# Moving the per-pair logit product out of `b_ps` into the spare columns of the attention output PSUM tensor, with the evacuation, the head-merge transpose and the matching waits rearranged

A Trainium2 kernel in raw Bass, reviewed for correctness before it was run.

## The reference

~~~python
import numpy as np
import jax
import jax.numpy as jnp
def _softmax(x, axis=-1):
    return jax.nn.softmax(x, axis=axis)
def _gelu(x):
    return jax.nn.gelu(x, approximate=True)
def _silu(x):
    return jax.nn.silu(x)
def _sigmoid(x):
    return jax.nn.sigmoid(x)
def _layernorm(x, axis=-1, eps=1e-05):
    m = jnp.mean(x, axis=axis, keepdims=True)
    v = jnp.var(x, axis=axis, keepdims=True)
    return (x - m) / jnp.sqrt(v + eps)
def _scatter_add(tgt, idx, src, axis=0):
    return tgt.at[idx].add(src)
def _segment_sum(src, seg, n):
    return jax.ops.segment_sum(src, seg, n)
kernel_name = 'mk_flamingo_gated_d1_seqx_r8_5a0d71'
def setup_inputs(seed: int=0):
    np.random.seed(seed)
    _w = jnp.asarray
    def _rec_inputs():
        import jax
        import jax.numpy as jnp
        _rk = jax.random.key(seed)
        x = 7.22e-05 + 1 * jax.random.normal(jax.random.fold_in(_rk, 1), (32, 64, 512), jnp.float32)
        _lenS = 64 - jax.random.randint(jax.random.fold_in(_rk, 7), (32,), 0, max(1, 64 // 4) + 1, jnp.int32)
        _lenS2 = 64 - jax.random.randint(jax.random.fold_in(_rk, 8), (32,), 0, max(1, 64 // 4) + 1, jnp.int32)
        _ctx_4096P = jax.random.normal(jax.random.fold_in(_rk, 11), (32, 16, 512), jnp.float32)
        _ctx_4096c = jax.random.dirichlet(jax.random.fold_in(_rk, 511), 0.3 * jnp.ones((16,), jnp.float32), (32, 64))
        _ctx_4096t = jnp.einsum('bsk,bkd->bsd', _ctx_4096c, _ctx_4096P)
        _ctx_4096t = _ctx_4096t * jax.lax.rsqrt(jnp.mean(jnp.square(_ctx_4096t)) + 1e-12) * 0.953939
        ctx_4096 = 4.13588e-05 + 0.999923 * (_ctx_4096t + 0.3 * jax.random.normal(jax.random.fold_in(_rk, 611), (32, 64, 512), jnp.float32))
        _g = jax.random.normal(jax.random.fold_in(_rk, 9001), (2, 1), jnp.float32)
        _g = jnp.sign(_g) * jnp.maximum(jnp.abs(_g), 1.0) + (_g == 0) * 1.0
        g_xattn = _g[0]
        g_ffn = _g[1]
        return (x, ctx_4096, g_xattn, g_ffn)
    x, ctx_4096, g_xattn, g_ffn = _rec_inputs()
    def _L0_xattn_setup():
        import jax, jax.numpy as jnp
        import numpy as np
        HEADS = 8
        WINDOW = 16
        def _pointwise(W, b, t):
            return jnp.einsum('oc,bct->bot', W, t) + b[None, :, None]
        key = jax.random.key(seed)
        ks = jax.random.split(key, 10)
        B, C, T = (4, 64, 512)
        s = 0.02
        return {'x': jax.random.normal(ks[0], (B, C, T), jnp.float32), 'cond': jax.random.normal(ks[1], (B, C, T), jnp.float32), 'Wq': jax.random.normal(ks[2], (C, C), jnp.float32) * s, 'bq': jnp.zeros((C,), jnp.float32), 'Wk': jax.random.normal(ks[3], (C, C), jnp.float32) * s, 'bk': jnp.zeros((C,), jnp.float32), 'Wv': jax.random.normal(ks[4], (C, C), jnp.float32) * s, 'bv': jnp.zeros((C,), jnp.float32), 'Wo': jax.random.normal(ks[5], (C, C), jnp.float32) * s, 'bo': jnp.zeros((C,), jnp.float32)}
    _L0_xattn_all = _L0_xattn_setup()
    _L0_xattn_in = {k: v for k, v in _L0_xattn_all.items() if k in ('Wq', 'bq', 'Wk', 'bk', 'Wv', 'bv', 'Wo', 'bo')}
    del _L0_xattn_all
    def _L0_ffn_setup():
        import jax, jax.numpy as jnp
        import numpy as np
        N_STREAMS = 4
        DIM = 128
        SINKHORN_ITERS = 50
        SINKHORN_TAU = 0.1
        RMS_EPS = 1.1920929e-07
        def sinkhorn_log(logits, num_iters=SINKHORN_ITERS, tau=SINKHORN_TAU):
            Z = logits / tau
            u0 = jnp.zeros(Z.shape[:-1], Z.dtype)
            v0 = jnp.zeros_like(u0)
            def step(carry, _):
                u, v = carry
                u = -jax.nn.logsumexp(Z + v[..., None, :], axis=-1)
                v = -jax.nn.logsumexp(Z + u[..., :, None], axis=-2)
                return ((u, v), None)
            (u, v), _ = jax.lax.scan(step, (u0, v0), None, length=num_iters)
            return jnp.exp(Z + u[..., :, None] + v[..., None, :])
        key = jax.random.key(seed)
        ks = jax.random.split(key, 6)
        B, T = (4, 256)
        n, C = (N_STREAMS, DIM)
        wd = n * C
        x = jax.random.normal(ks[0], (B, T, wd), dtype=jnp.float32)
        W_res = 0.01 * jax.random.normal(ks[1], (n * n, wd), dtype=jnp.float32)
        W_pre = 0.01 * jax.random.normal(ks[2], (n, wd), dtype=jnp.float32)
        W_post = 0.01 * jax.random.normal(ks[3], (n, wd), dtype=jnp.float32)
        H_res_base = jnp.full((n, n), -0.5, dtype=jnp.float32)
        H_res_base = H_res_base.at[jnp.arange(n), jnp.arange(n)].set(0.0)
        H_pre_base = jnp.zeros((n,), dtype=jnp.float32).at[0].set(1.0)
        H_post_base = jnp.zeros((n,), dtype=jnp.float32)
        gate = jnp.array([5.0], dtype=jnp.float32)
        W_branch = 1.0 / np.sqrt(C) * jax.random.normal(ks[4], (C, C), dtype=jnp.float32)
        return {'x': x, 'W_res': W_res, 'W_pre': W_pre, 'W_post': W_post, 'H_res_base': H_res_base, 'H_pre_base': H_pre_base, 'H_post_base': H_post_base, 'gate': gate, 'W_branch': W_branch}
    _L0_ffn_all = _L0_ffn_setup()
    _L0_ffn_in = {k: v for k, v in _L0_ffn_all.items() if k in ('W_res', 'W_pre', 'W_post', 'H_res_base', 'H_pre_base', 'H_post_base', 'gate', 'W_branch')}
    del _L0_ffn_all
    return {'x': x, 'ctx_4096': ctx_4096, 'g_xattn': g_xattn, 'g_ffn': g_ffn, 'L0_xattn_Wq': _L0_xattn_in['Wq'], 'L0_xattn_bq': _L0_xattn_in['bq'], 'L0_xattn_Wk': _L0_xattn_in['Wk'], 'L0_xattn_bk': _L0_xattn_in['bk'], 'L0_xattn_Wv': _L0_xattn_in['Wv'], 'L0_xattn_bv': _L0_xattn_in['bv'], 'L0_xattn_Wo': _L0_xattn_in['Wo'], 'L0_xattn_bo': _L0_xattn_in['bo'], 'L0_ffn_W_res': _L0_ffn_in['W_res'], 'L0_ffn_W_pre': _L0_ffn_in['W_pre'], 'L0_ffn_W_post': _L0_ffn_in['W_post'], 'L0_ffn_H_res_base': _L0_ffn_in['H_res_base'], 'L0_ffn_H_pre_base': _L0_ffn_in['H_pre_base'], 'L0_ffn_H_post_base': _L0_ffn_in['H_post_base'], 'L0_ffn_gate': _L0_ffn_in['gate'], 'L0_ffn_W_branch': _L0_ffn_in['W_branch']}
def reference(x, ctx_4096, g_xattn, g_ffn, L0_xattn_Wq, L0_xattn_bq, L0_xattn_Wk, L0_xattn_bk, L0_xattn_Wv, L0_xattn_bv, L0_xattn_Wo, L0_xattn_bo, L0_ffn_W_res, L0_ffn_W_pre, L0_ffn_W_post, L0_ffn_H_res_base, L0_ffn_H_pre_base, L0_ffn_H_post_base, L0_ffn_gate, L0_ffn_W_branch):
    import jax
    import jax.numpy as jnp
    def _L0_xattn_ref(x, cond, Wq, bq, Wk, bk, Wv, bv, Wo, bo):
        import jax, jax.numpy as jnp
        import numpy as np
        HEADS = 8
        WINDOW = 16
        def _pointwise(W, b, t):
            return jnp.einsum('oc,bct->bot', W, t) + b[None, :, None]
        B, C, T = x.shape
        H, W = (HEADS, WINDOW)
        hd = C // H
        scale = hd ** (-0.5)
        pad_left = W // 2
        pad_right = W - pad_left - 1
        q = _pointwise(Wq, bq, x)
        k = _pointwise(Wk, bk, cond)
        v = _pointwise(Wv, bv, cond)
        k = jnp.pad(k, ((0, 0), (0, 0), (pad_left, pad_right)))
        v = jnp.pad(v, ((0, 0), (0, 0), (pad_left, pad_right)))
        idx = jnp.arange(T)[:, None] + jnp.arange(W)[None, :]
        k_win = k[:, :, idx].reshape(B, H, hd, T, W)
        v_win = v[:, :, idx].reshape(B, H, hd, T, W)
        qh = q.reshape(B, H, hd, T)
        dots = jnp.einsum('bhdt,bhdtw->bhtw', qh, k_win) * scale
        attn = jax.nn.softmax(dots, axis=-1)
        out = jnp.einsum('bhtw,bhdtw->bhdt', attn, v_win)
        out = out.reshape(B, C, T)
        return _pointwise(Wo, bo, out)
    def _L0_ffn_ref(x, W_res, W_pre, W_post, H_res_base, H_pre_base, H_post_base, gate, W_branch):
        import jax, jax.numpy as jnp
        import numpy as np
        N_STREAMS = 4
        DIM = 128
        SINKHORN_ITERS = 50
        SINKHORN_TAU = 0.1
        RMS_EPS = 1.1920929e-07
        def sinkhorn_log(logits, num_iters=SINKHORN_ITERS, tau=SINKHORN_TAU):
            Z = logits / tau
            u0 = jnp.zeros(Z.shape[:-1], Z.dtype)
            v0 = jnp.zeros_like(u0)
            def step(carry, _):
                u, v = carry
                u = -jax.nn.logsumexp(Z + v[..., None, :], axis=-1)
                v = -jax.nn.logsumexp(Z + u[..., :, None], axis=-2)
                return ((u, v), None)
            (u, v), _ = jax.lax.scan(step, (u0, v0), None, length=num_iters)
            return jnp.exp(Z + u[..., :, None] + v[..., None, :])
        B, T, nC = x.shape
        n = N_STREAMS
        C = nC // n
        x_norm = x * jax.lax.rsqrt(jnp.mean(x * x, axis=-1, keepdims=True) + RMS_EPS)
        H_res_logits = (x_norm @ W_res.T).reshape(B, T, n, n) + H_res_base
        H_pre_logits = x_norm @ W_pre.T + H_pre_base
        H_post_logits = x_norm @ W_post.T + H_post_base
        H_res = sinkhorn_log(H_res_logits)
        H_pre = jax.nn.softmax(H_pre_logits, axis=-1)
        H_post = jax.nn.softmax(H_post_logits, axis=-1)
        g = jax.nn.sigmoid(gate)[0]
        I = jnp.eye(n, dtype=H_res.dtype)
        H_res = (1.0 - g) * I + g * H_res
        x_streams = x.reshape(B, T, n, C)
        x_pre = jnp.einsum('btnc,btn->btc', x_streams, H_pre)
        y = x_pre @ W_branch
        x_mixed = jnp.einsum('btij,btjc->btic', H_res, x_streams)
        y_distributed = jnp.einsum('btc,btn->btnc', y, H_post)
        return (x_mixed + y_distributed).reshape(B, T, nC)
    x = x + jnp.tanh(g_xattn[0]) * _L0_xattn_ref(_layernorm(x, axis=-1), ctx_4096, L0_xattn_Wq, L0_xattn_bq, L0_xattn_Wk, L0_xattn_bk, L0_xattn_Wv, L0_xattn_bv, L0_xattn_Wo, L0_xattn_bo)
    x = x + jnp.tanh(g_ffn[0]) * _L0_ffn_ref(_layernorm(x, axis=-1), L0_ffn_W_res, L0_ffn_W_pre, L0_ffn_W_post, L0_ffn_H_res_base, L0_ffn_H_pre_base, L0_ffn_H_post_base, L0_ffn_gate, L0_ffn_W_branch)
    return x
_drawn_inputs = setup_inputs
def setup_inputs(seed=0):
    import zlib
    import numpy as np
    out = dict(_drawn_inputs(seed))
    spreads = {'L0_xattn_bq': (0.0, 0.8),
     'L0_xattn_bk': (0.0, 2.0),
     'L0_xattn_bv': (0.0, 0.642),
     'L0_xattn_bo': (0.0, 0.1),
     'L0_ffn_H_post_base': (0.0, 0.335)}
    factors = {'ctx_4096': 8.0, 'L0_xattn_Wq': 8.0, 'L0_xattn_Wk': 8.0, 'L0_xattn_Wv': 8.0}
    for name, (base, spread) in spreads.items():
        noise = np.random.default_rng([zlib.crc32(name.encode()), seed]).standard_normal(out[name].shape)
        drawn = base * np.exp(spread * noise) if base else spread * noise
        out[name] = jnp.asarray(drawn.astype(out[name].dtype))
    for name, factor in factors.items():
        out[name] = (out[name] * factor).astype(out[name].dtype)
    return out
~~~

## The kernel before

This version passed the check below.

Parts that the change does not touch are left out, as marked.

~~~python
from contextlib import ExitStack
import numpy as np
import concourse.bass as bass
from concourse import mybir
F32 = mybir.dt.float32
BF16 = mybir.dt.bfloat16
ALU = mybir.AluOpType
ACT = mybir.ActivationFunctionType
AX = mybir.AxisListType
P = 128
B, C, T = 32, 64, 512
HEADS, WINDOW = 8, 16
HD = C // HEADS
SCALE = float(HD) ** -0.5
PAD = WINDOW // 2
U, V = 4, 4
TB = 32
NTB = T // TB
KW = 48
NBLK = NTB + 1
TP = NBLK * TB
VW = TB + 1
PAIRS = B // 2
GT = 4
NG = NTB // GT
GROUPS = PAIRS * NG
NS, DIM = 4, 128
NTOK = B * C
TILES = NTOK * NS // P
QT = P // TB
NLOG = NS * NS + 2 * NS
NG1 = NS + 1
ITERS = 50
TAU = 0.1
LN_EPS = 1e-5
RMS_EPS = 1.1920929e-07
NEG = -1e30
LIFT = 2.0 ** 100
LN_LIFT = 100 * float(np.log(2.0))
C_BQ, C_BK, C_BV, C_BO, C_GX, C_GF, C_GATE, C_BASE = 0, 1, 2, 3, 4, 5, 6, 7
NSMALL = C_BASE + NLOG
K_ID, K_MASK, K_TOK, K_HEAD = 0, P, P + KW, 2 * P + KW
NCONST = K_HEAD + V
NPICK = NS * P + 2 * (NS - 1)
HALVES = 2 * (ITERS - 1)
STREAMS = 3
UNROLL = 7
assert (ITERS - 1) % UNROLL == 0
class Step:
# ... lines 50 to 62 left out
    def uses(self):
        return self.i * (self.per // 2) + (self.c // 2 + 1)
class Group:
    def __init__(self, step, g):
        self.step, self.g = step.at(g // NG), g % NG
    def at(self, off):
        return Group(self.step, self.g + off)
    def exists(self):
        return self.step.exists()
    @property
    def n(self):
        return self.step.i * (2 * NG) + (self.step.c * NG + self.g)
    @property
    def b(self):
        return self.g % 2
def build(nc, x, ctxin, small, consts, pick_rows, w4, wl, wb, out, xn_dram):
    with ExitStack() as ctx:
        def sb(name, shape, dt=F32):
            return ctx.enter_context(nc.sbuf_tensor(name, shape, dt))
        def pb(name, shape):
            return ctx.enter_context(nc.psum_tensor(name, shape, F32))
        def sem(name):
            return ctx.enter_context(nc.semaphore(name))
# ... lines 86 to 90 left out
        w4_sb = sb("w4_sb", [P, 4, P])
        wl_sb = sb("wl_sb", [P, NS, NLOG])
        wb_sb = sb("wb_sb", [P, DIM])
        ident = consts_sb[:, K_ID:K_ID + P]
# ... lines 95 to 105 left out
        k_bd = [sb(f"k_bd{b}", [P, V, TP]) for b in range(2)]
        v_t = [sb(f"v_t{b}", [P, NBLK, VW]) for b in range(2)]
        v_bd = [sb(f"v_bd{b}", [P, U, NBLK, VW]) for b in range(2)]
        stats1 = sb("stats1", [P, 6])
        mv1 = [sb(f"mv1_{b}", [P, 2]) for b in range(2)]
        ln1 = [sb(f"ln1_{b}", [P, 4]) for b in range(2)]
        negmax = [sb(f"negmax{b}", [P, GT * V]) for b in range(2)]
        prob = [sb(f"prob{b}", [P, GT * V, 2 * TB]) for b in range(2)]
        prob_t = [sb(f"prob_t{b}", [P, 2, GT, P]) for b in range(2)]
        den = [sb(f"den{b}", [P, GT, U]) for b in range(2)]
        rden = [sb(f"rden{b}", [P, GT, U]) for b in range(2)]
        o_t = [sb(f"o_t{b}", [P, NTB * U, HD]) for b in range(2)]
        o_c = [sb(f"o_c{b}", [P, T]) for b in range(2)]
        x2 = [sb(f"x2_{b}", [P, T]) for b in range(2)]
        stats2 = sb("stats2", [P, 6])
        mv2 = [sb(f"mv2_{b}", [P, 2]) for b in range(2)]
        ln2 = [sb(f"ln2_{b}", [P, 4]) for b in range(2)]
        xn2 = [sb(f"xn2_{b}", [P, T]) for b in range(2)]
        mv_all = sb("mv_all", [P, PAIRS, 2])
        xr = [sb(f"xr{b}", [P, QT, DIM]) for b in range(2)]
        xr_all = sb("xr_all", [P, PAIRS, QT * DIM])
        xr_t = [sb(f"xr_t{b}", [P, QT * P]) for b in range(2)]
        z_all = sb("z_all", [P, PAIRS, QT * DIM])
        logit = sb("logit", [P, PAIRS, NLOG])
        s_ps = [pb(f"s_ps{b}", [P, 2, 512]) for b in range(2)]
        o_ps = pb("o_ps", [P, GT, 256])
        a_ps = pb("a_ps", [P, 512])
        b_ps = pb("b_ps", [P, 512])
        NZERO = 13
        small_ld, w_ld, const_ld, wf_ld = (sem(s) for s in ("small_ld", "w_ld", "const_ld", "wf_ld"))
        zeroed, cleared, const_rdy, gain_rdy, settled = (
            sem(s) for s in ("zeroed", "cleared", "const_rdy", "gain_rdy", "settled"))
        act_g, vec_g = sem("act_g"), sem("vec_g")
        x_ld, c_ld, r_ld, xr_ld = sem2("x_ld"), sem2("c_ld"), sem2("r_ld"), sem2("xr_ld")
        vx, xn_st = sem2("vx"), sem2("xn_st")
        st1_raw, st1, ln1_a, y1, nw1, xn_rdy = (sem(s) for s in ("st1_raw", "st1", "ln1_a", "y1", "nw1", "xn_rdy"))
        q_mm, k_mm, v_mm, q_ev, k_ev, v_ev, vt = (sem(s) for s in ("q_mm", "k_mm", "v_mm", "q_ev", "k_ev", "v_ev", "vt"))
        sc, mx, sub, ex, tr, pv, dn, rd, ov, nrm = (
            sem(s) for s in ("sc", "mx", "sub", "ex", "tr", "pv", "dn", "rd", "ov", "nrm"))
        oc, wo, xres, x2_rdy = sem("oc"), sem("wo"), sem("xres"), sem("x2_rdy")
        st2_raw, st2, mvc, ln2_a, y2, nw2, xn2_rdy = (
            sem(s) for s in ("st2_raw", "st2", "mvc", "ln2_a", "y2", "nw2", "xn2_rdy"))
        xt_mm, xt_ev, l_mm, l_ev, z_mm, z_ev = (sem(s) for s in ("xt_mm", "xt_ev", "l_mm", "l_ev", "z_mm", "z_ev"))
        def settle(eng):
            eng.sem_inc(settled, 1)
        def run_pairs(eng, program, after_first=lambda: None, before_last=lambda: None):
            program(Step(-1, 0))
# ... lines 153 to 164 left out
            program(Step(PAIRS // 2 + 1, 0))
        def row(t, s):
            return t[:, bass.ds(s.p, 1), :].rearrange("p a n -> p (a n)")
        x_pair = x.rearrange("(q b) c t -> q (b c) t", b=2)
        ctx_pair = ctxin.rearrange("(q b) c t -> q (b c) t", b=2)
        xn_pair = xn_dram.rearrange("(q r) n -> q r n", r=P)
        xn_tile = xn_dram.rearrange("(q t r) (j n) -> q (r j) t n", t=QT, r=TB, j=NS)
        def pick(ap, s):
            return ap[bass.ds(s.p, 1)].rearrange("a r n -> (a r) n")
        def pick_tile(ap, s):
            return ap[bass.ds(s.p, 1)].rearrange("a r t n -> (a r) t n")
        hbd = [sb(f"hbd{b}", [P, QT, TB, NS]) for b in range(2)]
        gbd = [sb(f"gbd{b}", [P, QT, TB, NS]) for b in range(2)]
        h_tok = sb("h_tok", [P, PAIRS, NS, NS])
        g_tok = sb("g_tok", [P, PAIRS, NS, NG1])
        h_row = sb("h_row", [P, QT, PAIRS, NS])
        g_row = sb("g_row", [P, QT, PAIRS, NG1])
        tok = sb("tok", [P, 8, PAIRS])
        gates = sb("gates", [P, PAIRS, 2, NS])
# ... lines 184 to 204 left out
        def flat(t):
            return t[:].rearrange("p a b -> p (a b)") if len(t.shape) == 3 else t[:].rearrange("p a b c -> p (a b c)")
        out_rows = out.rearrange("b c n -> (b c) n").rearrange("(q t r) (j n) -> q (r j) t n", t=QT, r=TB, j=NS)
        m_ps = [s_ps[0][:, 0, :], s_ps[1][:, 0, :], s_ps[0][:, 1, :], s_ps[1][:, 1, :]]
        h_bd = hbd + gbd
        tok_mask = consts_sb[:, K_TOK:K_TOK + P].rearrange("p (t i) -> p t i", i=NS).unsqueeze(1)\
            .broadcast_to([P, QT, TB, NS])
        def run_mix(eng, program, per=2):
            for c in range(per):
# ... lines 214 to 219 left out
        def own_token(t, s):
            return of_pair(t, s, slice(0, NS)).unsqueeze(2).broadcast_to([P, QT, TB, NS])
        def tiles(t):
            return t.rearrange("p (t n) -> p t n", t=QT)
        def refine_and_apply(eng, s, mv, ln, step, src, dst, done):
            var, y, t = mv[:, 1:2], ln[:, 1:2], ln[:, 2:3]
# ... lines 226 to 241 left out
        with nc.Block() as block:
            @block.sync
            def _(sp):
# ... lines 245 to 254 left out
                load_ctx(Step(0, 1))
                sp.dma_start(wl_sb[:], wl).then_inc(wf_ld, 16)
                sp.dma_start(wb_sb[:], wb).then_inc(wf_ld, 16)
                sp.dma_start(pick_sb[:], pick_rows).then_inc(pick_ld, 16)
                def pair(s):
                    s2, s1, m1, m2 = s.at(2), s.at(1), s.at(-1), s.at(-2)
                    if s2.exists() and s.exists():
                        sp.wait_ge(xn_rdy, s.p + 1)
# ... lines 263 to 265 left out
                        load_ctx(s2)
                    if m1.exists():
                        if m1.at(-2).exists():
                            sp.wait_ge(x2_rdy, m1.p - 1)
                        sp.dma_start(x_res[m1.b][:], pick(x_pair, m1)).then_inc(r_ld[m1.b], 16)
                    if m2.exists():
                        sp.wait_ge(xn2_rdy, m2.p + 1)
# ... lines 273 to 279 left out
                    if s1.exists():
                        sp.wait_ge(vt, s1.p + 1)
                        settle(sp)
                        last = Group(s1.at(-2), NG - 1)
                        if s1.fixed and s1.p == 0:
                            sp.wait_ge(cleared, 3)
# ... lines 286 to 291 left out
                for k in range(4):
                    q = slice(k * PAIRS // 4, (k + 1) * PAIRS // 4)
                    sp.dma_start(xr_all[:, q].rearrange("p q (t n) -> p q t n", t=QT),
                                 xn_tile[q].rearrange("q p t n -> p q t n")).then_inc(xr_all_ld, 16)
                def store(s):
                    sp.wait_ge(out_rdy, s.p + 1)
                    settle(sp)
                    sp.dma_start(pick_tile(out_rows, s), tiles(row(z_all, s))).then_inc(out_st, 16)
                run_mix(sp, store)
                sp.wait_ge(out_st, 16 * PAIRS)
            @block.tensor
            def _(pe):
                pe.wait_ge(w_ld, 16)
                def scores(n):
# ... lines 306 to 315 left out
                    for h in range(2):
# ... lines 317 to 319 left out
                        for e in range(2):
                            tb = n.g * GT + 2 * h + e
                            t0 = tb * TB
                            mm = pe.matmul(s_ps[n.b][:, h, e * V * KW:(e + 1) * V * KW],
                                           q_bd[s.b][:, tb].rearrange("p u t -> p (u t)"),
                                           k_bd[s.b][:, :, t0:t0 + KW], start=False, stop=(e == 1), skip_group_check=True)
                    mm.then_inc(sc, 1)
                def values(n):
                    s = n.step
# ... lines 329 to 331 left out
                    if n.at(-1).exists():
                        pe.wait_ge(ov, n.n)
                    for e in range(GT):
                        for k in range(2):
                            mm = pe.matmul(o_ps[:, e, 0:U * VW], prob_t[n.b][:, k, e, :],
                                           v_bd[s.b][:, :, n.g * GT + e + k, :], start=(k == 0), stop=(k == 1))
                    mm.then_inc(pv, 1)
                def rows_transposed(m, s1):
                    pe.wait_ge(xr_ld[m.b], m.uses * 16)
                    if s1.exists():
                        pe.wait_ge(v_ev, s1.p + 1)
                    else:
                        pe.wait_ge(z_ev, m.p)
                    for t in range(QT):
                        mm = pe.transpose(a_ps[:, t * P:(t + 1) * P], xr[m.b][:, t, :], ident)
                    mm.then_inc(xt_mm, 1)
                def logits(m):
                    if m.fixed and m.p == 0:
                        pe.wait_ge(wf_ld, 32)
                    pe.wait_ge(xt_ev, m.p + 1)
                    if m.at(1).exists():
                        pe.wait_ge(x2_rdy, m.p + 2)
                    else:
                        pe.wait_ge(l_ev, m.p)
                    for j in range(NS):
                        mm = pe.matmul(b_ps[:, 0:NLOG], xr_t[m.b][:, j:QT * P:NS], wl_sb[:, j, :],
                                       start=(j == 0), stop=(j == NS - 1))
                    mm.then_inc(l_mm, 1)
                def branch(m, s1):
                    if s1.exists():
                        pe.wait_ge(q_ev, s1.p + 1)
                    for t in range(QT):
                        mm = pe.matmul(a_ps[:, t * DIM:(t + 1) * DIM], xr_t[m.b][:, t * P:(t + 1) * P], wb_sb[:],
                                       start=True, stop=True)
                    mm.then_inc(z_mm, 1)
                def pair(s):
                    s1, m1, m2, m3 = s.at(1), s.at(-1), s.at(-2), s.at(-3)
                    for g in range(NG):
                        n = Group(s, g)
                        if n.exists():
                            scores(n)
                        if n.at(-2).exists():
                            values(n.at(-2))
                        if g == 3 and m2.exists():
                            rows_transposed(m2, s1)
                        if g == 0 and s1.exists():
                            pe.wait_ge(xn_rdy, s1.p + 1)
                            if m3.exists():
                                pe.wait_ge(xt_ev, m3.p + 1)
                            elif s.exists():
                                pe.wait_ge(v_ev, s.p + 1)
                            pe.matmul(a_ps[:], w4_sb[:, 0, :], xn[s1.b][:], start=True, stop=True).then_inc(q_mm, 1)
                        if g == 0 and m3.exists():
                            logits(m3)
                        if g == 1 and s1.exists():
                            pe.wait_ge(c_ld[s1.b], s1.uses * 16)
                            if m3.exists():
                                pe.wait_ge(l_ev, m3.p + 1)
                            elif m2.exists():
                                pe.wait_ge(x2_rdy, m2.p + 1)
                            elif s.exists():
                                pe.wait_ge(k_ev, s.p + 1)
                            pe.matmul(b_ps[:], w4_sb[:, 1, :], ctx_in[s1.b][:], start=True, stop=True).then_inc(k_mm, 1)
                        if g == 1 and m3.exists():
                            branch(m3, s1)
                        if g == 2 and s1.exists():
                            if m3.exists():
                                pe.wait_ge(z_ev, m3.p + 1)
                            else:
                                pe.wait_ge(q_ev, s1.p + 1)
                            pe.matmul(a_ps[:], w4_sb[:, 2, :], ctx_in[s1.b][:], start=True, stop=True).then_inc(v_mm, 1)
                        if g == 3 and m1.exists():
                            pe.wait_ge(oc, m1.p + 1)
                            if s1.exists():
                                pe.wait_ge(k_ev, s1.p + 1)
                            else:
                                pe.wait_ge(l_ev, m3.p + 1)
                            pe.matmul(b_ps[:], w4_sb[:, 3, :], o_c[m1.b][:], start=True, stop=True).then_inc(wo, 1)
                run_pairs(pe, pair)
                pe.wait_ge(sub, GROUPS)
                pe.wait_ge(z_ev, PAIRS)
                def to_rows(src, n, dst, done):
                    for t in range(QT):
                        for j in range(NS):
                            c0 = t * P + NS - 1 - j
                            mm = pe.matmul(dst[:, t * PAIRS * n:(t + 1) * PAIRS * n].rearrange("p (a k) -> p a k", k=n),
                                           pick_sb[:, c0:c0 + P], src[:, :, j, :], start=(j == 0), stop=(j == NS - 1))
                    mm.then_inc(done, 1)
                def branch_mixed(s):
                    pe.wait_ge(g_rdy, s.p + 1)
                    if s.at(-2).exists():
                        pe.wait_ge(gz_ev, s.p - 1)
                    for t in range(QT):
                        mm = pe.matmul(m_ps[s.b][:, t * DIM:(t + 1) * DIM], gbd[s.b][:, t].rearrange("p a i -> p (a i)"),
                                       row(z_all, s)[:, t * DIM:(t + 1) * DIM], start=True, stop=True)
                    mm.then_inc(gz_mm, 1)
                def rows_mixed(s):
                    pe.wait_ge(h_rdy[s.b], s.uses)
                    if s.at(-4).exists():
                        pe.wait_ge(out_rdy, s.p - 3)
                    for t in range(QT):
                        mm = pe.matmul(m_ps[s.c % 4][:, t * DIM:(t + 1) * DIM],
                                       h_bd[s.c % 4][:, t].rearrange("p a i -> p (a i)"),
                                       row(xr_all, s)[:, t * DIM:(t + 1) * DIM], start=True, stop=True)
                    mm.then_inc(hx_mm, 1)
                pe.wait_ge(pick_ld, 16)
                pe.wait_ge(vec_b, VB["g"])
                to_rows(g_tok, NG1, a_ps, g_mv)
                run_mix(pe, branch_mixed)
                pe.wait_ge(vec_b, VB["h"])
                to_rows(h_tok, NS, b_ps, h_mv)
                pe.wait_ge(gz_ev, PAIRS)
                pe.wait_ge(xr_all_ld, 16 * 4)
                run_mix(pe, rows_mixed, 4)
            @block.vector
            def _(v):
# ... lines 448 to 453 left out
                for t in v_t:
                    v.memset(t[:, :, TB:VW], 1.0).then_inc(zeroed, 1)
                for t in prob:
                    v.memset(t[:, :, KW:2 * TB], 0.0).then_inc(zeroed, 1)
# ... lines 458 to 464 left out
                    v.reciprocal(gains[:, 7:8], gains[:, 6:7]).then_inc(vec_g, 1)
                    v.wait_ge(vec_g, 2)
                    v.tensor_tensor(gains[:, 4:5], gains[:, 7:8], gains[:, 1:2], ALU.mult).then_inc(vec_g, 1)
                    v.wait_ge(vec_g, 3)
                    v.tensor_tensor(gains[:, 5:6], gains[:, 1:2], gains[:, 4:5], ALU.subtract).then_inc(gain_rdy, 1)
                    v.wait_ge(small_ld, 16)
                    v.tensor_tensor(gains[:, 3:4], gains[:, 0:1], small_sb[:, C_BO:C_BO + 1],
                                    ALU.mult).then_inc(gain_rdy, 1)
                    v.tensor_tensor(bk_head[:], head_mask, small_sb[:, C_BK:C_BK + 1].broadcast_to([P, V]),
                                    ALU.mult).then_inc(gain_rdy, 1)
                    v.wait_ge(gain_rdy, 3)
                    v.wait_ge(zeroed, NZERO)
                    for t in (v_bd[0], q_bd[1], v_bd[1]):
                        v.memset(t[:], 0.0).then_inc(cleared, 1)
                def pair(s):
                    s2, s1, m1, m2, m3 = s.at(2), s.at(1), s.at(-1), s.at(-2), s.at(-3)
                    for g in range(NG):
                        n = Group(s, g)
                        if g == 3 and s2.fixed and s2.p == 0:
                            normalise_input(v, s2)
                        if n.exists():
                            scores = s_ps[n.b][:, :, 0:2 * V * KW].rearrange("p h (a k) -> p h a k", k=KW)
                            v.wait_ge(sc, n.n + 1)
                            v.tensor_reduce(negmax[n.b][:].rearrange("p (h a) -> p h a", h=2), scores,
                                            AX.X, ALU.max, negate=True).then_inc(mx, 1)
                            v.wait_ge(mx, n.n + 1)
                            if n.at(-2).exists():
                                v.wait_ge(tr, n.n - 1)
                            v.tensor_tensor(prob[n.b][:, :, 0:KW].rearrange("p (h a) k -> p h a k", h=2), scores,
                                            negmax[n.b][:].rearrange("p (h a) -> p h a", h=2).unsqueeze(3)
                                            .broadcast_to([P, 2, 2 * V, KW]), ALU.add).then_inc(sub, 1)
                        if g == 1 and m2.exists():
                            v.wait_ge(y2, m2.p + 1)
                            if m2.at(-2).exists():
                                v.wait_ge(xn_st[m2.b], (m2.uses - 1) * 16)
                            refine_and_apply(v, m2, mv2[m2.b], ln2[m2.b], nw2, x2[m2.b][:], xn2[m2.b][:], xn2_rdy)
                        if n.at(-3).exists():
                            m = n.at(-3)
                            v.wait_ge(dn, m.n + 1)
                            if m.at(-2).exists():
                                v.wait_ge(nrm, m.n - 1)
                            v.reciprocal(rden[m.b][:], den[m.b][:]).then_inc(rd, 1)
                        if n.at(-1).exists():
                            m = n.at(-1)
                            v.wait_ge(ex, m.n + 1)
                            if m.at(-2).exists():
                                v.wait_ge(pv, m.n - 1)
                            v.transpose(prob_t[m.b][:].rearrange("p k e (a t) -> p k (e a) t", t=TB),
                                        prob[m.b][:].rearrange("p a (k s) -> p k a s", k=2)).then_inc(tr, 1)
                        if g == 3 and m1.exists():
                            v.wait_ge(nrm, m1.p * NG + NG)
                            if m1.at(-2).exists():
                                v.wait_ge(wo, m1.p - 1)
                            v.transpose(o_c[m1.b][:], o_t[m1.b][:].rearrange("p a d -> p (a d)")).then_inc(oc, 1)
                        if g == 2 and s2.exists():
                            v.wait_ge(x_ld[s2.b], s2.uses * 16)
                            if s.at(1).exists():
                                v.wait_ge(st1, s2.p)
                            v.bn_stats(stats1[:], x_in[s2.b][:]).then_inc(st1_raw, 1)
                            v.wait_ge(st1_raw, s2.p + 1)
                            if s.exists():
                                v.wait_ge(xn_rdy, s.p + 1)
                            settle(v)
                            v.bn_aggr(mv1[s2.b][:], stats1[:]).then_inc(st1, 1)
                        if g == 3 and s1.exists():
                            v.wait_ge(v_ev, s1.p + 1)
                            if m1.exists():
                                v.wait_ge(vx[s1.b], (s1.uses - 1) * 16 * U)
                            v.transpose(v_t[s1.b][:, :, 0:TB], v_sb[s1.b][:].rearrange("p (a t) -> p a t", t=TB))\
                                .then_inc(vt, 1)
                        if g == 0 and m2.exists():
                            v.wait_ge(wo, m2.p + 1)
                            v.wait_ge(xres, m2.p + 1)
                            if m2.at(-2).exists():
                                v.wait_ge(xn2_rdy, m2.p - 1)
                            v.scalar_tensor_tensor(x2[m2.b][:], b_ps[:], gains[:, 0:1], x_res[m2.b][:],
                                                   ALU.mult, ALU.add).then_inc(x2_rdy, 1)
                            v.wait_ge(x2_rdy, m2.p + 1)
                            if m3.exists():
                                v.wait_ge(mvc, m2.p)
                            v.bn_stats(stats2[:], x2[m2.b][:]).then_inc(st2_raw, 1)
                            v.wait_ge(st2_raw, m2.p + 1)
                            settle(v)
                            v.bn_aggr(mv2[m2.b][:], stats2[:]).then_inc(st2, 1)
                            v.wait_ge(st2, m2.p + 1)
                            v.tensor_copy(row(mv_all, m2), mv2[m2.b][:]).then_inc(mvc, 1)
                        if g == 0 and m3.exists():
                            v.wait_ge(l_mm, m3.p + 1)
                            v.tensor_copy(row(logit, m3), b_ps[:, 0:NLOG]).then_inc(l_ev, 1)
                n = [0]
                def link(ins, name=None):
                    n[0] += 1
                    ins.then_inc(vec_b, 1)
                    v.wait_ge(vec_b, n[0])
                    assert name is None or VB[name] == n[0], (name, n[0])
                def newton(arg, dst):
                    y, t, w = tok[:, 1, :], tok[:, 0, :], tok[:, 2, :]
                    link(v.tensor_tensor(t, arg, y, ALU.mult))
                    link(v.tensor_tensor(w, t, y, ALU.mult))
                    link(v.tensor_scalar(t, w, -0.5, 1.5, ALU.mult, ALU.add))
                    link(v.tensor_tensor(dst, t, y, ALU.mult))
                rstd, rrms, std, diag, w = (tok[:, k, :] for k in (3, 4, 5, 6, 7))
                var, mean = mv_all[:, :, 1], mv_all[:, :, 0]
                def deviations():
                    v.wait_ge(act_b, 2)
                    link(v.tensor_scalar(w, var, LN_EPS, None, ALU.add))
                    newton(w, rstd)
                    link(v.tensor_tensor(std, w, rstd, ALU.mult))
                    link(v.tensor_scalar(diag, std, gains[:, 5:6], None, ALU.add))
# ... lines 574 to 578 left out
                run_pairs(v, pair, clear, deviations)
                v.wait_ge(l_ev, PAIRS)
                link(v.tensor_tensor(logit[:], logit[:], rrms.unsqueeze(2).broadcast_to([P, PAIRS, NLOG]), ALU.mult))
                link(v.tensor_tensor(logit[:], logit[:], small_sb[:, C_BASE:C_BASE + NLOG].unsqueeze(1)
                                     .broadcast_to([P, PAIRS, NLOG]), ALU.add))
                zl = logit[:, :, 0:NS * NS].rearrange("p a (i j) -> p a i j", i=NS)
                link(v.tensor_reduce(sums[:], zl, AX.X, ALU.max))
                link(v.tensor_tensor(m4[:], zl, over_j(sums, whole), ALU.subtract), "z_sub")
                gl = logit[:, :, NS * NS:].rearrange("p a (k n) -> p a k n", k=2)
                gate_shape = [P, PAIRS, 2, NS]
                link(v.tensor_reduce(gates_m[:, 0], gl, AX.X, ALU.max))
# ... lines 590 to 648 left out
                def rows_out(s):
                    v.wait_ge(hx_mm, s.p + 1)
                    v.wait_ge(y_rdy, s.p + 1)
                    v.tensor_tensor(row(z_all, s), m_ps[s.c % 4], row(z_all, s), ALU.add).then_inc(out_rdy, 1)
                def mix_pair(s):
                    if s.b == 0:
# ... lines 655 to 663 left out
            def _(a):
# ... lines 665 to 669 left out
                def pair(s):
                    s2, s1, m2, m3 = s.at(2), s.at(1), s.at(-2), s.at(-3)
                    for g in range(NG):
                        n = Group(s, g)
                        if g == 1 and s1.exists():
                            a.wait_ge(q_mm, s1.p + 1)
                            if s1.fixed and s1.p < 2:
                                a.wait_ge(cleared if s1.p else zeroed, 3 if s1.p else NZERO)
                            if s1.at(-2).exists():
                                a.wait_ge(sc, s1.at(-1).p * NG)
                            for u in range(U):
                                r = slice(TB * u, TB * u + TB)
# ... lines 682 to 684 left out
                            ins.then_inc(q_ev, 1)
                        if g == 2 and m3.exists():
                            a.wait_ge(z_mm, m3.p + 1)
                            a.copy(row(z_all, m3), a_ps[:]).then_inc(z_ev, 1)
                        if g == 2 and s1.exists():
                            a.wait_ge(k_mm, s1.p + 1)
# ... lines 691 to 693 left out
                            for h in range(V):
                                ins = a.activation(k_bd[s1.b][:, h, PAD:PAD + T], b_ps[:], ACT.Identity,
                                                   scale=head_mask[:, h:h + 1], bias=bk_head[:, h:h + 1])
                            ins.then_inc(k_ev, 1)
                        if g == 3 and s1.exists():
                            a.wait_ge(v_mm, s1.p + 1)
                            if s1.at(-2).exists():
                                a.wait_ge(vt, s1.p - 1)
                            a.activation(v_sb[s1.b][:, PAD:PAD + T], a_ps[:], ACT.Identity,
                                         bias=small_sb[:, C_BV:C_BV + 1]).then_inc(v_ev, 1)
                        if g == 3 and s2.exists():
                            a.wait_ge(st1, s2.p + 1)
                            if s.exists():
                                a.wait_ge(xn_rdy, s.p + 1)
                            a.activation(ln1[s2.b][:, 0:1], mv1[s2.b][:, 1:2], ACT.Ln, bias=LN_EPS).then_inc(ln1_a, 1)
                            a.wait_ge(ln1_a, s2.p + 1)
                            a.activation(ln1[s2.b][:, 1:2], ln1[s2.b][:, 0:1], ACT.Exp, scale=-0.5).then_inc(y1, 1)
                        if g == 3 and m2.exists():
                            a.wait_ge(xt_mm, m2.p + 1)
                            if m2.at(-2).exists():
                                a.wait_ge(z_mm, m2.p - 1)
                            a.copy(xr_t[m2.b][:], a_ps[:]).then_inc(xt_ev, 1)
                        if n.exists():
                            a.wait_ge(sub, n.n + 1)
                            a.activation(prob[n.b][:, :, 0:KW], prob[n.b][:, :, 0:KW], ACT.Exp, scale=SCALE).then_inc(ex, 1)
                        if n.at(-2).exists():
                            m = n.at(-2)
                            a.wait_ge(pv, m.n + 1)
                            if m.at(-2).exists():
                                a.wait_ge(rd, m.n - 1)
                            o_all = o_ps[:, :, 0:U * VW].rearrange("p e (u w) -> p e u w", w=VW)
                            a.copy(den[m.b][:], o_all[:, :, :, TB]).then_inc(dn, 1)
                            if m.g == 0 and m.step.at(-2).exists():
                                a.wait_ge(oc, m.step.p - 1)
                            for h in range(V):
                                r = slice(TB * h, TB * h + TB)
                                dst = o_t[m.step.b][r, m.g * GT * U:(m.g + 1) * GT * U, :]
                                ins = a.copy(dst.rearrange("p (e u) d -> p e u d", u=U),
                                             o_all[r, :, :, h * HD:(h + 1) * HD])
                            ins.then_inc(ov, 1)
                        if g == 0 and m2.exists():
                            a.wait_ge(st2, m2.p + 1)
                            if m2.at(-2).exists():
                                a.wait_ge(xn2_rdy, m2.p - 1)
                            a.activation(ln2[m2.b][:, 0:1], mv2[m2.b][:, 1:2], ACT.Ln, bias=LN_EPS).then_inc(ln2_a, 1)
                            a.wait_ge(ln2_a, m2.p + 1)
# ... lines 740 to 785 left out
                def copy_branch(s):
                    a.wait_ge(gz_mm, s.p + 1)
                    a.copy(row(z_all, s), m_ps[s.b]).then_inc(gz_ev, 1)
                def seven(i, copies=False):
                    for it in range(UNROLL):
# ... lines 791 to 794 left out
                a.wait_ge(g_mv, 1)
                a.copy(flat(g_row), a_ps[:, 0:QT * PAIRS * NG1]).then_inc(g_row_rdy, 1)
                seven(1)
                with a.Fori(2, 2 + PAIRS // 4) as i:
# ... lines 799 to 801 left out
                a.wait_ge(h_mv, 1)
                a.copy(flat(h_row), b_ps[:, 0:QT * PAIRS * NS]).then_inc(h_row_rdy, 1)
            @block.gpsimd
            def _(pool):
                pool.memset(q_bd[0][:], 0.0).then_inc(zeroed, 1)
                def pair(s):
                    s2, m1 = s.at(2), s.at(-1)
                    for g in range(NG):
                        n = Group(s, g)
                        if n.at(-3).exists():
                            m = n.at(-3)
                            pool.wait_ge(ov, m.n + 1)
                            pool.wait_ge(rd, m.n + 1)
                            o = o_t[m.step.b][:, m.g * GT * U:(m.g + 1) * GT * U, :]
                            pool.tensor_tensor(o, o, rden[m.b][:].rearrange("p e u -> p (e u)").unsqueeze(2)
                                               .broadcast_to([P, GT * U, HD]), ALU.mult).then_inc(nrm, 1)
                        if g == 1 and m1.exists():
                            if m1.fixed and m1.p == 0:
                                pool.wait_ge(gain_rdy, 3)
                            pool.wait_ge(r_ld[m1.b], m1.uses * 16)
                            settle(pool)
                            pool.tensor_scalar(x_res[m1.b][:], x_res[m1.b][:], gains[:, 3:4], None,
                                               ALU.add).then_inc(xres, 1)
                        if g == 3 and s2.exists() and not (s2.fixed and s2.p == 0):
# ... lines 826 to 833 left out
                def add_mean(s):
                    pool.wait_ge(gz_ev, s.p + 1)
                    y = tiles(row(z_all, s))
                    pool.tensor_tensor(y, y, of_pair(g_row, s, slice(NS, NG1)).broadcast_to([P, QT, DIM]),
                                       ALU.add).then_inc(y_rdy, 1)
                pool.wait_ge(g_row_rdy, 1)
# ... lines 840 to 851 left out
VB = {"w": 10, "z_sub": 18, "gates_sub": 20, "row_sum": 21, "col_sub": 24, "col_sum": 27, "col_ln": 30, "g": 32, "h": 34}
def kernel(**inputs):
# ... lines 854 to 881 left out
    wl = np.concatenate([a["L0_ffn_W_res"], a["L0_ffn_W_pre"], a["L0_ffn_W_post"]])
    wl = np.ascontiguousarray(wl.reshape(NLOG, NS, DIM).transpose(2, 1, 0))
    pick_rows = np.zeros((P, NPICK), f32)
    pick_rows[np.arange(P), NS * np.arange(P) + NS - 1] = 1.0
# ... lines 886 to 888 left out
    aps = [nc.dram_tensor(k, val.shape, F32, kind="ExternalInput").ap() for k, val in arrays.items()]
    out = nc.dram_tensor("out", (B, C, T), F32, kind="ExternalOutput").ap()
    xn_dram = nc.dram_tensor("xn_scratch", (NTOK, T), F32, kind="Internal").ap()
# ... lines 892 to 895 left out
~~~

## The change

The change takes the 24-column logit product off the shared bank `b_ps`, so that the key projection and the output projection no longer queue behind it. The product goes to `l_ps`, the unused columns after the four 33-wide value blocks in `o_ps`, and TensorE issues it ahead of the values matmuls once the previous value block has been copied out. ScalarE evacuates it in place of VectorE, in a slot just after the exponential. VectorE's transpose into `o_c` moves to the head of its group so that the output projection can start sooner.

~~~diff
--- before.py
+++ after.py
@@ -128,8 +128,9 @@
         z_all = sb("z_all", [P, PAIRS, QT * DIM])
         logit = sb("logit", [P, PAIRS, NLOG])
         s_ps = [pb(f"s_ps{b}", [P, 2, 512]) for b in range(2)]
         o_ps = pb("o_ps", [P, GT, 256])
+        l_ps = o_ps[:, 0, U * VW:U * VW + NLOG]
         a_ps = pb("a_ps", [P, 512])
         b_ps = pb("b_ps", [P, 512])
         NZERO = 13
         small_ld, w_ld, const_ld, wf_ld = (sem(s) for s in ("small_ld", "w_ld", "const_ld", "wf_ld"))
@@ -348,14 +349,12 @@
                 def logits(m):
                     if m.fixed and m.p == 0:
                         pe.wait_ge(wf_ld, 32)
                     pe.wait_ge(xt_ev, m.p + 1)
-                    if m.at(1).exists():
-                        pe.wait_ge(x2_rdy, m.p + 2)
-                    else:
-                        pe.wait_ge(l_ev, m.p)
+                    before = Group(m, 3 * NG - 3)
+                    pe.wait_ge(ov, before.n + 1 if before.exists() else GROUPS)
                     for j in range(NS):
-                        mm = pe.matmul(b_ps[:, 0:NLOG], xr_t[m.b][:, j:QT * P:NS], wl_sb[:, j, :],
+                        mm = pe.matmul(l_ps, xr_t[m.b][:, j:QT * P:NS], wl_sb[:, j, :],
                                        start=(j == 0), stop=(j == NS - 1))
                     mm.then_inc(l_mm, 1)
                 def branch(m, s1):
                     if s1.exists():
@@ -369,8 +368,10 @@
                     for g in range(NG):
                         n = Group(s, g)
                         if n.exists():
                             scores(n)
+                        if g == 0 and m3.exists():
+                            logits(m3)
                         if n.at(-2).exists():
                             values(n.at(-2))
                         if g == 3 and m2.exists():
                             rows_transposed(m2, s1)
@@ -380,15 +381,11 @@
                                 pe.wait_ge(xt_ev, m3.p + 1)
                             elif s.exists():
                                 pe.wait_ge(v_ev, s.p + 1)
                             pe.matmul(a_ps[:], w4_sb[:, 0, :], xn[s1.b][:], start=True, stop=True).then_inc(q_mm, 1)
-                        if g == 0 and m3.exists():
-                            logits(m3)
                         if g == 1 and s1.exists():
                             pe.wait_ge(c_ld[s1.b], s1.uses * 16)
-                            if m3.exists():
-                                pe.wait_ge(l_ev, m3.p + 1)
-                            elif m2.exists():
+                            if m2.exists():
                                 pe.wait_ge(x2_rdy, m2.p + 1)
                             elif s.exists():
                                 pe.wait_ge(k_ev, s.p + 1)
                             pe.matmul(b_ps[:], w4_sb[:, 1, :], ctx_in[s1.b][:], start=True, stop=True).then_inc(k_mm, 1)
@@ -403,14 +400,13 @@
                         if g == 3 and m1.exists():
                             pe.wait_ge(oc, m1.p + 1)
                             if s1.exists():
                                 pe.wait_ge(k_ev, s1.p + 1)
-                            else:
-                                pe.wait_ge(l_ev, m3.p + 1)
                             pe.matmul(b_ps[:], w4_sb[:, 3, :], o_c[m1.b][:], start=True, stop=True).then_inc(wo, 1)
                 run_pairs(pe, pair)
                 pe.wait_ge(sub, GROUPS)
                 pe.wait_ge(z_ev, PAIRS)
+                pe.wait_ge(l_ev, PAIRS)
                 def to_rows(src, n, dst, done):
                     for t in range(QT):
                         for j in range(NS):
                             c0 = t * P + NS - 1 - j
@@ -481,8 +477,13 @@
                     for g in range(NG):
                         n = Group(s, g)
                         if g == 3 and s2.fixed and s2.p == 0:
                             normalise_input(v, s2)
+                        if g == 3 and m1.exists():
+                            v.wait_ge(nrm, m1.p * NG + NG)
+                            if m1.at(-2).exists():
+                                v.wait_ge(wo, m1.p - 1)
+                            v.transpose(o_c[m1.b][:], o_t[m1.b][:].rearrange("p a d -> p (a d)")).then_inc(oc, 1)
                         if n.exists():
                             scores = s_ps[n.b][:, :, 0:2 * V * KW].rearrange("p h (a k) -> p h a k", k=KW)
                             v.wait_ge(sc, n.n + 1)
                             v.tensor_reduce(negmax[n.b][:].rearrange("p (h a) -> p h a", h=2), scores,
@@ -510,13 +511,8 @@
                             if m.at(-2).exists():
                                 v.wait_ge(pv, m.n - 1)
                             v.transpose(prob_t[m.b][:].rearrange("p k e (a t) -> p k (e a) t", t=TB),
                                         prob[m.b][:].rearrange("p a (k s) -> p k a s", k=2)).then_inc(tr, 1)
-                        if g == 3 and m1.exists():
-                            v.wait_ge(nrm, m1.p * NG + NG)
-                            if m1.at(-2).exists():
-                                v.wait_ge(wo, m1.p - 1)
-                            v.transpose(o_c[m1.b][:], o_t[m1.b][:].rearrange("p a d -> p (a d)")).then_inc(oc, 1)
                         if g == 2 and s2.exists():
                             v.wait_ge(x_ld[s2.b], s2.uses * 16)
                             if s.at(1).exists():
                                 v.wait_ge(st1, s2.p)
@@ -547,11 +543,8 @@
                             settle(v)
                             v.bn_aggr(mv2[m2.b][:], stats2[:]).then_inc(st2, 1)
                             v.wait_ge(st2, m2.p + 1)
                             v.tensor_copy(row(mv_all, m2), mv2[m2.b][:]).then_inc(mvc, 1)
-                        if g == 0 and m3.exists():
-                            v.wait_ge(l_mm, m3.p + 1)
-                            v.tensor_copy(row(logit, m3), b_ps[:, 0:NLOG]).then_inc(l_ev, 1)
                 n = [0]
                 def link(ins, name=None):
                     n[0] += 1
                     ins.then_inc(vec_b, 1)
@@ -715,8 +708,11 @@
                             a.copy(xr_t[m2.b][:], a_ps[:]).then_inc(xt_ev, 1)
                         if n.exists():
                             a.wait_ge(sub, n.n + 1)
                             a.activation(prob[n.b][:, :, 0:KW], prob[n.b][:, :, 0:KW], ACT.Exp, scale=SCALE).then_inc(ex, 1)
+                        if g == 0 and m3.exists():
+                            a.wait_ge(l_mm, m3.p + 1)
+                            a.copy(row(logit, m3), l_ps).then_inc(l_ev, 1)
                         if n.at(-2).exists():
                             m = n.at(-2)
                             a.wait_ge(pv, m.n + 1)
                             if m.at(-2).exists():
~~~

## The check

The check is the build for the chip, then a run in the instruction-level simulator with its race detector on. The run must end, and the outputs must be finite and agree with the reference within bounds. The ways it can end:

A. it passes
B. a data race: two accesses to the same memory (SBUF, PSUM or DRAM) that nothing orders, a PSUM bank conflict among them
C. a semaphore race: a wait that different increments can meet, or an increment or clear that is not ordered with a wait and can change what the wait sees
D. deadlock or hang: instructions wait on each other for ever, whether the build finds the cycle, the simulator stops, or the run times out
E. NaN or inf turns up in an output or on the way
F. wrong values: finite, but they differ from the reference by more than the check allows
G. a read of memory that was never written or still holds another tile's data, or an access out of bounds
H. the build refuses the kernel: no space, an operand or instruction that the hardware rules do not allow, or a check of the builder such as low-precision accumulation
I. the chip stops the program with an error

## The review, before the run

**Layout.** `o_ps` is `[P, 4, 256]` fp32, which is 4 KiB per partition or two banks. Blocks e=0 and e=1 share the first bank. `U * VW` is 132, so `l_ps` is columns 132 to 155 of block 0. It overlaps no value column and stays inside the bank. The output `[P, 24]` fits `row(logit, m3)`.

**Accumulation flags.** `logits` runs its four matmuls to the end before `values` starts, on one in-order engine. No two groups are open at once in the bank. A later `start=True` clears written bits and not data, so a finished `l_ps` would survive it.

**Logits against the previous value block.** `Group(m, 3 * NG - 3)` is offset 9, i.e. step m+2 = s-1, g=1, which is n-3 for n=(s,0). `wait_ge(ov, before.n + 1)` therefore covers ScalarE's last read of that block. For m=14 and m=15 the wait falls back to 64, and no value block remains. Safe.

**Reuse of `l_ps` by the next logits.** `xt_ev >= m.p + 1` is raised by ScalarE at g=3 of the preceding step, after the preceding logit copy in ScalarE's order. Safe, including m=15.

**Next value block against the logit copy.** At g=0 TensorE issues `scores(n)`, `logits(m3)`, `values(n-2)`. ScalarE does exp(n), then `a.wait_ge(l_mm, m3.p + 1)` and `a.copy(row(logit, m3), l_ps)`.

The visible wait in `values` is `pe.wait_ge(ov, n.n)`. For group n-2 that is the count for n-3, which `logits` has already waited for, and ScalarE raised it one iteration before the copy. The three elided lines predate the change; they plausibly wait for `tr` and the `vx` loads. `tr` for n-2 comes from VectorE in iteration n-1, again before the copy.

No visible wait on `l_ev` stands between `logits` and `values`. The only ones are VectorE's and TensorE's `wait_ge(l_ev, PAIRS)` after all pairs. `l_mm` fires before `values`, and ScalarE waits for `pv` only after the copy.

So TensorE may write columns 0–131 and 256–387 while ScalarE reads columns 132–155 of the same bank, in all four quadrants. The bytes are disjoint, but the Trainium skill's PSUM page makes bank and quadrant the unit of collision, for disjoint columns too. This occurs for s=3 to 16, fourteen times. In the old code the logits sat in `b_ps`, and the next write there waited for `l_ev`.

**`b_ps`.** `k_mm` waits for `x2_rdy(m2+1)`. `wo` waits for `k_ev` or, with no s1, only for `oc`. VectorE raises that `oc` after itself waiting for `x2_rdy(m2+1)`. Safe without `l_ev`. The final `to_rows` into `b_ps` follows the `vec_b` chain.

**`a_ps` and `xr_t`.** `q_mm` still waits for `xt_ev`. `branch` follows `logits`, which waits for `xt_ev`. `xr_t` reuse waits for `z_mm`, which is later than the logits on TensorE. Safe.

**Moved transpose.** At (s,3) it needs `nrm` for (s-1,3). GpSimd does that at (s,2), from `ov` at (s,1) and `rd` at (s,2). These all come earlier, so no cycle. `o_c` and `o_t` reuse keep their `wo` and `oc` waits.

**Deadlock.** `scores(n)` precedes `logits`, so exp(n) never waits behind the logit product. From ScalarE, `logits` needs only work from step s-1 or earlier. No cycle found.

**Semaphores.** `l_ev` has one writer, ScalarE, with 16 increments. The waits for 16 match. The final logit reads on VectorE are covered.

**Numerics.** The same fp32 product and a plain copy. Nothing new.

**Least trusted place:** `values(n.at(-2))` right after `logits(m3)`, with the `l_ps` read still outstanding. A checker that compares only bytes would let it pass; one that orders by bank would not.

A 19%, B 72%, C 2%, D 3%, E 0.5%, F 1.5%, G 0.5%, H 1%, I 0.5%.

Forecast: B

## The result

The version failed with a data race.

~~~text
PsumBankConflict: PSUM bank conflict (core 0): Activation READ(o_ps) and the earlier PE WRITE(o_ps) both use PSUM bank 4, partitions 0-31, and nothing orders them: the earlier instruction is PE instruction #184 and engine Activation is only synchronized with PE instructions through #180. Two engines may not access one 2048-byte PSUM bank within the same 32-partition quadrant at the same time, reads included and whether or not their bytes overlap (here partitions 0-127 on PE and 0-127 on Activation): the bank is one single-ported RAM per partition and the hardware does not arbitrate. On trn2 the NEFF runs to completion and NRT reports TRAINIUM_NC_ERROR_TYPE_PSUM_COLLISION (NRT_EXEC_COMPLETED_WITH_ERR, code 1004), a colliding read can return corrupted data and a colliding Activation or DVE write is mostly dropped; measured for every pairing of a PE write, an Activation read or write and a DVE read or write in one block, clean across quadrants and across banks. Order the two with a semaphore wait, or put them on different banks. (neuron-cc's scheduler fences such pairs, in a pass concourse does not run; Tile serializes the accesses to each PSUM bank.)
Prior Instruction I-563 :  PE Matmult out=[dt.float32@o_ps_set+256:[[1024, 128], [1, 132]]] in=[dt.float32@v_bd0_set+330:[[2244, 128], [561, 4], [1, 33]], dt.float32@prob_t0_set+640:[[1024, 128], [1, 128]]] start_tensor_calc=False stop_tensor_calc=True tile_size=(128, 128) tile_position=(0, 0) 
Current Instruction I-2779 : ACT TensorCopy wait:S[l_mm]>=1 out=[dt.float32@logit_set:[[384, 128], [1, 24]]] in=[dt.float32@o_ps_set+132:[[1024, 128], [1, 24]]]  update:S[l_ev]++1
~~~

## The repair

A later version passed the same check. Against the failing version:

~~~diff
--- before.py
+++ after.py
@@ -705,18 +705,20 @@
                             a.wait_ge(xt_mm, m2.p + 1)
                             if m2.at(-2).exists():
                                 a.wait_ge(z_mm, m2.p - 1)
                             a.copy(xr_t[m2.b][:], a_ps[:]).then_inc(xt_ev, 1)
                         if n.exists():
                             a.wait_ge(sub, n.n + 1)
                             a.activation(prob[n.b][:, :, 0:KW], prob[n.b][:, :, 0:KW], ACT.Exp, scale=SCALE).then_inc(ex, 1)
                         if g == 0 and m3.exists():
                             a.wait_ge(l_mm, m3.p + 1)
+                            if n.at(-2).exists():
+                                a.wait_ge(pv, n.n - 1)
                             a.copy(row(logit, m3), l_ps).then_inc(l_ev, 1)
                         if n.at(-2).exists():
                             m = n.at(-2)
                             a.wait_ge(pv, m.n + 1)
                             if m.at(-2).exists():
                                 a.wait_ge(rd, m.n - 1)
                             o_all = o_ps[:, :, 0:U * VW].rearrange("p e (u w) -> p e u w", w=VW)
                             a.copy(den[m.b][:], o_all[:, :, :, TB]).then_inc(dn, 1)
                             if m.g == 0 and m.step.at(-2).exists():
~~~

## Why

**The fault.** The change puts `l_ps = o_ps[:, 0, U * VW:U * VW + NLOG]` in the same 2 KiB bank as value blocks e=0 and e=1. TensorE issues `logits(m3)` and then, with no wait on the logit copy, `values(n.at(-2))`. ScalarE runs `a.wait_ge(l_mm, m3.p + 1)` and then `a.copy(row(logit, m3), l_ps)`. Its `a.wait_ge(pv, m.n + 1)` comes only after that copy. From the moment `l_mm` fires, TensorE's value matmuls and ScalarE's read of `l_ps` are free to run together.

**The message, counted out.**
- `wait:S[l_mm]>=1` gives m3.p = 0, so this is s.p = 3, and n = (3, 0) has n.n = 12.
- The PE operand `v_bd0_set+330` is 330 / 33 = block 10 = `n.g * GT + e + k`. `prob_t0_set+640` is 512 + 128, so k=1 and e=1, which gives g = 2. The output at `o_ps_set+256` is also e=1. The write belongs to `values` of group (2, 2), which is n-2.
- `l_mm` is raised by the last logit matmul, which fits "only synchronized with PE instructions through #180". The next four matmuls are (e,k) = (0,0), (0,1), (1,0), (1,1), so the fourth is #184. It is also the last write of that call into this bank.
- The two `s_ps` tensors take two banks each. That is consistent with bank 4 for the first half of `o_ps`.

The written columns are 256 to 387 and the read columns 132 to 155. No byte is shared. The objection is to the bank, over all four quadrants.

**The repair.** It adds `if n.at(-2).exists(): a.wait_ge(pv, n.n - 1)` before the copy. Here n.n - 1 = 11, the count that `values` of group 10 raises on its last matmul. It is the same count that ScalarE waited for directly after the copy, so that wait is in effect repeated one step earlier.

This is a cure, not a way of silencing the check. All eight matmuls have finished before the read begins. The next PE write to `o_ps` is `values` of group n-1, which waits `pe.wait_ge(ov, n.n)`. ScalarE raises that `ov` count after the logit copy in its own order.

The logits survive the value matmuls. Those write other columns, and `start=True` clears written bits and not data. No cycle arises, because those value matmuls wait for `ov` of group n-3, which ScalarE raised one iteration earlier, and for nothing later in ScalarE's order that the code above shows.

By the code, the condition covers s.p = 3 to 16, the trips in which a value block follows the logits. At s.p = 17 and 18 group n-2 does not exist, so no value block follows and no wait is needed.

**Lines with no part in it.** The moved `v.transpose(o_c[m1.b][:], ...)`, the dropped `l_ev` waits around `b_ps`, the `ov` wait on `before`, and the final `pe.wait_ge(l_ev, PAIRS)` all stand unchanged in the version that passed.

**Not settled.** The report names one trip, and that the other thirteen conflict comes from the code. The check stopped here, so no run shows whether the failing version's output would have been wrong. A wait on `l_ev` placed between `logits` and `values` on TensorE would also order the two, not run.

## On a chip

It can do harm on a chip when the two accesses overlap: the run can end with status 1004, and the logit copy can read wrong values, near the edge of the overlap even without that status. This rests on the tool message and on the PSUM page of the Trainium skill, which measured a TensorE write against a ScalarE read on one bank and quadrant, disjoint columns included. How often these two overlap in time on hardware is not shown.

## The review in hindsight

The review was right about the letter, the place and the pair of engines. The deciding step was: "`l_mm` fires before `values`, and ScalarE waits for `pv` only after the copy." It reached this by listing the visible waits on `l_ev`, which all come after the last pair, and the visible `ov` wait in front of `values`, and by finding that this wait, and the `tr` wait it supposed in the elided lines, are met an iteration before the copy.

It then judged the pair by bank and quadrant rather than by byte. It wrote down both column ranges, including 256–387, which is the block that the tool reported. Its count of trips, s=3 to 16, agrees with the condition in the repair.

It also compared with the old arrangement, in which the next write to `b_ps` waited for `l_ev`, and so identified the protection that the move lost. The safe verdicts on `b_ps`, `a_ps`, the transpose and deadlock agree with the later version that passed with those lines unchanged. No real flaw stands out.

## What to carry to other kernels

When a result moves into the spare columns of a PSUM tensor, list every engine that touches that bank, and not only the columns. Any two engines on one bank and quadrant need a semaphore order, even when their bytes are disjoint. Look at what the producer issues right after the semaphore that releases the reader: if it writes the same bank again, the reader must wait for that later work and the writes after it for the read, or the producer must wait for the read before it writes. A wait that stands one line below the read does not protect it.
